# A change to a kernel

A Trainium2 kernel in raw Bass. Each change is traced through the code before it is run; then its result is given, and at the end why.

## The inputs

From the reference program:

~~~python
kernel_name = 'mk_lm_tower_d1_tok_ids1024_r4_8096b7'
~~~

The reference program's inputs, by name, type and shape:

~~~text
x: int32 [32, 128]
L0_tok_emb_W: float32 [256, 64]
L0_tok_emb_b: float32 [256]
L0_tok_Wq: float32 [256, 256]
L0_tok_bq: float32 [256]
L0_tok_Wk: float32 [256, 256]
L0_tok_bk: float32 [256]
L0_tok_Wv: float32 [256, 256]
L0_tok_bv: float32 [256]
L0_tok_Wo: float32 [256, 256]
L0_tok_bo: float32 [256]
L0_attn_Wq: float32 [256, 256]
L0_attn_Wk: float32 [256, 256]
L0_attn_Wv: float32 [256, 256]
L0_attn_Wbeta: float32 [256, 16]
L0_attn_Wg: float32 [256, 256]
L0_attn_Wout: float32 [256, 256]
L0_attn_ln_g: float32 [256]
L0_attn_ln_b: float32 [256]
L0_ffn_gate_w: float32 [32, 256]
L0_ffn_gate_b: float32 [32]
L0_ffn_w1: float32 [32, 257, 1024]
L0_ffn_w2: float32 [32, 1025, 256]
~~~

## The kernel

This version passes the check below. Parts that the changes do not touch are left out, as marked.

~~~python
import concourse.bass as bass
from concourse import mybir
from contextlib import ExitStack
F32 = mybir.dt.float32
I32 = mybir.dt.int32
ALU = mybir.AluOpType
ACT = mybir.ActivationFunctionType
AX = mybir.AxisListType
P = 128
B, T = 32, 128
E, C = 256, 64
H, D = 16, 16
X, HID, TOPK = 32, 1024, 8
KT = E // P
PAIRS = B // 2
HP = H // 2
GB = P // H
QB = P // X
QUADS = B // QB
NPROJ = 4 * E + H
HT = HID // P
EPS = 1e-5
BIG = 1e30
START = 16
class Chain:
    def __init__(self, eng, sem):
        self.eng, self.sem, self.base, self.k, self.i, self.per, self.first = eng, sem, 0, 0, None, 0, 0
# ... lines 28 to 31 left out
    def link(self, ins):
        self.k += 1
        ins.then_inc(self.sem, 1)
        self.eng.wait_ge(self.sem, self.value())
# ... lines 36 to 38 left out
        assert self.k == self.per, (self.k, self.per)
        self.base, self.k, self.i = self.base + (end - self.first) * self.per, 0, None
def tower(nc, a, out):
    with ExitStack() as life:
        sems = {}
        fresh = []
        def sem(name):
            assert name not in sems, name
            sems[name] = life.enter_context(nc.semaphore(name))
            if "chain" not in name:
                fresh.append(sems[name])
            return sems[name]
        def sb(ctx, name, shape, dt=F32, side=None):
            return ctx.enter_context(nc.sbuf_tensor(name, shape, dt, **({"side": side} if side else {})))
        def pb(ctx, name, width):
            return ctx.enter_context(nc.psum_tensor(name, [P, width], F32))
        def start(sp):
            for s in fresh:
                sp.sem_inc(s, START)
            fresh.clear()
        m = {"start": start, "vch": Chain(nc.vector, sem("v_chain")), "pch": Chain(nc.gpsimd, sem("p_chain"))}
        m["rec_out"] = nc.dram_tensor("rec_out", [B, E, T], F32, kind="Internal").ap()
        m["ident"] = sb(life, "ident", [P, P])
        m["mhalf"] = sb(life, "mhalf", [P, PAIRS])
        for name, shape in (("ln_gb", [P, 2, KT]), ("gb", [P, 1])):
            m[name] = sb(life, name, shape)
        pair_tab = sb(life, "pair_tab", [P, PAIRS, 2, E], side="right")
        late = sb(life, "late", [P, QB * HID], side="right")
        misc = sb(life, "misc", [P, HID], side="right")
        m["h_tab"], m["g_tab"] = pair_tab[:, :, 0], pair_tab[:, :, 1]
        m["onehot"] = late[:, 0:PAIRS * T].rearrange("p (r t) -> p r t", t=T)
        m["ao"] = [late[:, PAIRS * T + i * HID:PAIRS * T + (i + 1) * HID].rearrange("p (j k t) -> p j k t", k=KT, t=T)
                   for i in range(2)]
        m["w_out"] = misc[:, 0:KT * E].rearrange("p (k e) -> p k e", k=KT)
        m["gw"] = misc[0:X, KT * E:KT * E + E]
        m["sel"] = misc[:, 768:896].rearrange("p (q c) -> p q c", c=32)
        m["same_half"] = misc[:, 896:1024]
        for name, shape in (("cnt", [P, PAIRS]), ("stats6", [P, PAIRS, 6])):
            m[name] = sb(life, name, shape, side="right")
        held = life.enter_context(ExitStack())
        m["w_all"] = sb(held, "w_all", [P, KT, NPROJ])
        with ExitStack() as front:
            token_attention(nc, a, m, sem, lambda n, s, d=F32: sb(front, n, s, d))
        m["tab"] = sb(held, "tab", [P, PAIRS, 4, E])
        for name, shape in (("newton", [P, 4 * H]), ("norm2", [P, 2, 2 * H]), ("rnorm", [P, 2, 2 * H]),
                            ("sq", [P, 2, 2 * H, D]), ("beta", [P, PAIRS, H])):
            m[name] = sb(held, name, shape)
        with ExitStack() as front:
            recurrent_inputs(nc, a, m, sem, lambda n, s, d=F32: sb(front, n, s, d))
        with ExitStack() as mid:
            recurrence(nc, a, m, sem, lambda n, s, d=F32: sb(mid, n, s, d), lambda n, w: pb(mid, n, w))
        held.close()
        for name, shape in (("h2", [P, B, E]), ("picked", [P, QUADS, T]), ("merged", [P, KT, X, B]),
                            ("zy", [P, 3 * HID]), ("early", [P, 5, QB, HID])):
            m[name] = sb(life, name, shape)
        rows = pair_tab[:].rearrange("p (s j r) w e -> p s j (r w e)", s=2, j=QB)
# ... lines 95 to 100 stand in the diff
            recurrent_outputs(nc, a, m, sem, lambda n, s, d=F32: sb(mid, n, s, d))
        with ExitStack() as last:
            experts(nc, a, m, sem, lambda n, s, d=F32: sb(last, n, s, d), out)
def row_statistics(nc, ch, six, mean, var, tmp, eps):
    nc.vector.tensor_tensor(tmp, six[:, :, 1], six[:, :, 4], ALU.subtract)
    nc.vector.tensor_tensor(mean, six[:, :, 1], six[:, :, 4], ALU.add)
    ch.link(nc.vector.tensor_tensor(var, six[:, :, 2], six[:, :, 5], ALU.add))
    nc.vector.scalar_tensor_tensor(tmp, tmp, 0.25, tmp, ALU.mult, ALU.mult)
    nc.vector.tensor_scalar(mean, mean, 0.5, None, ALU.mult)
    ch.link(nc.vector.tensor_scalar(var, var, 1.0 / E, eps, ALU.mult, ALU.add))
    return nc.vector.tensor_tensor(var, var, tmp, ALU.add)
def inverse_root(nc, ch, x, y, t):
    ch.link(nc.vector.tensor_scalar(t.bitcast(I32), x.bitcast(I32), 1, None, ALU.logical_shift_right))
    ch.link(nc.vector.tensor_scalar(y.bitcast(I32), t.bitcast(I32), -1.0, float(0x5F3759DF), ALU.mult, ALU.add))
    for _ in range(3):
        ch.link(nc.vector.scalar_tensor_tensor(t, y, -0.5, y, ALU.mult, ALU.mult))
        ch.link(nc.vector.tensor_tensor(t, t, x, ALU.mult))
        ch.link(nc.vector.scalar_tensor_tensor(y, t, 1.5, y, ALU.add, ALU.mult))
def bcast_rows(vec, parts=P):
    return vec.partition_broadcast(parts)
def token_attention(nc, a, m, sem, sb):
    ident, onehot, h_tab = m["ident"], m["onehot"], m["h_tab"]
    emb_w = sb("emb_w", [P, KT, C])
    emb_bc = sb("emb_bc", [P, KT])
    w_nat = sb("w_nat", [P, 4, KT, E])
    w_t = sb("w_t", [P, 4, KT, E])
    bqk = sb("bqk", [P, 2, KT])
    bq_s = sb("bq_s", [P, KT])
    bv_b, bo_b = sb("bv_b", [P, E]), sb("bo_b", [P, E])
    tok = sb("tok", [P, PAIRS, T], I32)
    cid = sb("cid", [P, 1])
    col_head = sb("col_head", [P, GB])
    row_half = sb("row_half", [P, 2])
    ident64 = sb("ident64", [P, C])
    cnt, stats6, same_half = m["cnt"], m["stats6"], m["same_half"]
    cnt1, absent = sb("cnt1", [P, PAIRS]), sb("absent", [P, PAIRS])
    log_diag = sb("log_diag", [P, PAIRS, C])
    logc = sb("logc", [P, PAIRS, C])
    emb_t = sb("emb_t", [P, KT, P])
    q_t = sb("q_t", [P, KT, P])
    k_heads = sb("k_heads", [P, KT, GB, C])
    v_tab = sb("v_tab", [P, E])
    v_pair = sb("v_pair", [P, HP, 2, D])
    base = sb("base", [P, E])
    score = sb("score", [P, H, C])
    with ExitStack() as ctx:
        ps = [ctx.enter_context(nc.psum_tensor(f"s_ps{i}", [P, 512], F32)) for i in range(8)]
        block = ctx.enter_context(nc.Block())
        ld_w = [sem(f"ld_w{n}") for n in range(4)]
        ld_e, ld_bq, ld_bv, ld_x = (sem(n) for n in ("ld_e", "ld_bq", "ld_bv", "ld_x"))
        id_ok, bq_ok, masks, w_tp, w_cp = (sem(n) for n in ("id_ok", "bq_ok", "masks", "w_tp", "w_cp"))
        emb_ok, q_mm, q_ok, k_ok = (sem(n) for n in ("emb_ok", "q_mm", "q_ok", "k_ok"))
        s_mm, e_tp, c_dg, c_mm, c1_ok, ln_ok = (sem(n) for n in ("s_mm", "e_tp", "c_dg", "c_mm", "c1_ok", "ln_ok"))
        def weights(eng, n):
            w = ("L0_tok_Wq", "L0_tok_Wk", "L0_tok_Wv", "L0_tok_Wo")[n]
            eng.dma_start(w_nat[:, n], a[w].rearrange("(k p) i -> p k i", p=P)).then_inc(ld_w[n], 16)
        @block.sync
        def _(sp):
            for n in range(2):
                weights(sp, n)
            for s in range(2):
                src = a["x"].rearrange("(s r) t -> s (r t)", s=2)[s]
                sp.dma_start(tok[s * C:(s + 1) * C].rearrange("p r t -> p (r t)"), src.partition_broadcast(C))\
                    .then_inc(ld_x, 16)
            for n in range(2, 4):
                weights(sp, n)
        @block.scalar
        def _(act):
# ... lines 169 to 196 left out
            for k in range(2):
                act.wait_ge(c_mm, START + k + 1)
                nc.scalar.copy(logc[:, k * PAIRS // 2:(k + 1) * PAIRS // 2], ps[6 + k][:].rearrange("p (r c) -> p r c", c=C))
            copy_scores(1)
        @block.gpsimd
        def _(pool):
# ... lines 203 to 222 left out
            nc.gpsimd.tensor_tensor(ident64[:], ident[:, 0:C], ident[:, C:P], ALU.add).then_inc(masks, 1)
# ... lines 224 to 229 left out
        def _(dve):
            ch = m["vch"]
            dve.wait_ge(ld_e, START + 32)
            for k in range(KT):
                for s in range(2):
                    last = nc.vector.tensor_scalar(emb_t[:, k, s * C:(s + 1) * C], emb_w[:, k], emb_bc[:, k:k + 1],
                                                   None, ALU.add)
# ... lines 237 to 243 left out
            def keys(k):
                nc.vector.scalar_tensor_tensor(k_heads[:, k], ps[1][:, k * C:(k + 1) * C].unsqueeze(1)
                                               .broadcast_to([P, GB, C]), bqk[:, 1, k:k + 1],
                                               col_head[:].unsqueeze(2).broadcast_to([P, GB, C]), ALU.add, ALU.mult)\
# ... lines 248 to 252 left out
            ch.link(nc.vector.scalar_tensor_tensor(cnt1[:], absent[:], BIG, cnt1[:], ALU.mult, ALU.add))
            nc.vector.tensor_tensor(log_diag[:], ident64[:].unsqueeze(1).broadcast_to([P, PAIRS, C]),
                                    cnt1[:].unsqueeze(2).broadcast_to([P, PAIRS, C]), ALU.mult).then_inc(c_dg, 1)
# ... lines 256 to 258 left out
            ch.link(nc.vector.tensor_tensor(v_tab[:], ps[5][:, 0:E], bv_b[:], ALU.add))
# ... lines 260 to 262 left out
            ch.link(nc.vector.tensor_tensor(base[:], ps[5][:, E:2 * E], bo_b[:], ALU.add))
        @block.tensor
        def _(pe):
# ... lines 266 to 304 left out
            for k in range(2):
                nc.tensor.matmul(ps[6 + k][:], same_half[:],
                                 log_diag[:, k * PAIRS // 2:(k + 1) * PAIRS // 2].rearrange("p r c -> p (r c)"),
                                 start=True, stop=True).then_inc(c_mm, 1)
            scores(1)
    with ExitStack() as ctx:
# ... lines 311 to 327 left out
        def par(name):
            return [sem(f"{name}{i}") for i in range(2)]
# ... lines 330 to 333 left out
        TURNS = PAIRS // 2
# ... lines 335 to 343 left out
        def run(eng, work, enter=None, leave=None):
            prefix = turns(work)
            next(prefix)
            with eng.Fori(2, TURNS) as t:
# ... lines 348 to 355 left out
        ld_a = sem("ld_a")
        m["ld_a"] = ld_a
        @block.sync
        def _(sp):
            m["start"](sp)
            w_all = m["w_all"]
            for n, w in enumerate(("L0_attn_Wq", "L0_attn_Wk", "L0_attn_Wv", "L0_attn_Wg")):
                sp.dma_start(w_all[:, :, n * E:(n + 1) * E], a[w].rearrange("(k p) o -> p k o", p=P)).then_inc(ld_a, 16)
            sp.dma_start(w_all[:, :, 4 * E:], a["L0_attn_Wbeta"].rearrange("(k p) o -> p k o", p=P)).then_inc(ld_a, 16)
        @block.gpsimd
        def _(pool):
            def logits(i, s):
                pool.wait_ge(ex_ok[s], START + i)
                nc.gpsimd.tensor_tensor(logit[s][:], score[:],
                                        logc[:, bass.ds(2 * i + s, 1)].broadcast_to([P, H, C]), ALU.add)\
                    .then_inc(sc_ok[s], 1)
            def partial_sums(i, s):
# ... lines 373 to 375 left out
                nc.gpsimd.tensor_tensor(half[s][:], p[:, :, 0:C // 2], p[:, :, C // 2:], ALU.add).then_inc(hf_ok[s], 1)
# ... lines 377 to 379 left out
                nc.gpsimd.tensor_tensor(quarter[s][:], half[s][:, :, 0:C // 4], half[s][:, :, C // 4:], ALU.add)\
# ... lines 381 to 498 left out
UNITS = PAIRS * UN
TV = 2 * PAIRS
# ... lines 501 to 503 left out
def recurrent_inputs(nc, a, m, sem, sb):
# ... lines 505 to 507 left out
    wn = sb("wn", [P, PAIRS])
    wm = sb("wm", [P, 2, PAIRS])
    dm = sb("dm", [P, PAIRS])
    ex2 = sb("ex2", [P, PAIRS])
    mean_row, var_row = sb("mean_row", [P, PAIRS]), sb("var_row", [P, PAIRS])
    mean_b = sb("mean_b", [P, PAIRS])
    varb = sb("varb", [P, 2, PAIRS])
    rstd = sb("rstd", [P, 2, PAIRS])
    shift_b = sb("shift_b", [P, PAIRS])
    newton, norm2, rnorm, sq, beta = (m[n] for n in ("newton", "norm2", "rnorm", "sq", "beta"))
    with ExitStack() as ctx:
# ... lines 519 to 523 left out
        ps = [ctx.enter_context(nc.psum_tensor(f"st_ps{i}", [P, 512], F32)) for i in range(2)]
# ... lines 525 to 528 left out
        def par(name):
            return [sem(f"{name}{i}") for i in range(2)]
        w_ok, sum_mm, sh_ok, rd_ok = (sem(n) for n in ("w_ok", "sum_mm", "sh_ok", "rd_ok"))
        x_ok, xt_mm, xt_ok, qk_mm, vg_mm, raw_ok, bt_ok, sg_ok, vg_free = (
            par(n) for n in ("x_ok", "xt_mm", "xt_ok", "qk_mm", "vg_mm", "raw_ok", "bt_ok", "sg_ok", "vg_free"))
        TURNS = PAIRS // 2
        @block.sync
        def _(sp):
            m["start"](sp)
        @block.vector
        def _(dve):
# ... lines 540 to 545 left out
            ch.link(nc.vector.tensor_tensor(dm[:], mean_r, ps[0][:, 0:PAIRS], ALU.subtract))
            ch.link(nc.vector.tensor_tensor(ex2[:], dm[:], dm[:], ALU.mult))
            ch.link(nc.vector.tensor_tensor(ex2[:], ex2[:], var_r, ALU.add))
            nc.vector.tensor_tensor(wm[:, 1], wn[:], ex2[:], ALU.mult).then_inc(w_ok, 1)
            nc.vector.tensor_copy(mean_b[:], ps[0][:, 0:PAIRS])
            dve.wait_ge(sum_mm, START + 2)
            ch.link(nc.vector.tensor_scalar(varb[:, 0], ps[1][:, 0:PAIRS], EPS, None, ALU.add))
            ch.link(nc.vector.scalar_tensor_tensor(varb[:, 1], varb[:, 0], EPS, var_r, ALU.mult, ALU.add))
            flat = [v[:].rearrange("p n r -> p (n r)") for v in (varb, rstd)]
            inverse_root(nc, ch, flat[0], flat[1], newton[:, 0:2 * PAIRS])
            nc.vector.scalar_tensor_tensor(shift_b[:], mean_b[:], -1.0, rstd[:, 0], ALU.mult, ALU.mult)\
                .then_inc(sh_ok, 1)
            def rows(i, s):
# ... lines 559 to 578 left out
            def step(i, ahead=True):
                for s in range(2):
                    values(i, s)
                    if ahead:
                        rows(i + 2, s)
# ... lines 584 to 588 left out
            for i in range(2):
                for s in range(2):
                    rows(i, s)
# ... lines 592 to 633 left out
        def _(pe):
            for n in range(2):
                pe.wait_ge(w_ok, START + n + 1)
                nc.tensor.matmul(ps[n][:, 0:PAIRS], same_half[:], wm[:, n], start=True, stop=True).then_inc(sum_mm, 1)
# ... lines 638 to 692 left out
def recurrence(nc, a, m, sem, sb, pb):
# ... lines 694 to 707 left out
    TURNS = PAIRS // 2
    with ExitStack() as ctx:
        block = ctx.enter_context(nc.Block())
        (k_ok, st_ok, q_mm, q_ok, x_mm, u_mm, a_ok, t_dve, t_pool, t_act, sc_ok, rd_ok, sm_ok, oe_ok) = (
            sem(n) for n in ("rk_ok", "rst_ok", "rq_mm", "rq_ok", "rx_mm", "ru_mm", "ra_ok", "rt_dve", "rt_pool",
                             "rt_act", "rsc_ok", "rrd_ok", "rsm_ok", "roe_ok"))
        o_st = [sem(f"rec_st{k}") for k in range(KT)]
        o_w, o_ld = sem("o_w"), [sem(f"o_ld{i}") for i in range(2)]
        m["o_st"], m["o_w"], m["o_ld"] = o_st, o_w, o_ld
        @block.sync
        def _(sp):
            m["start"](sp)
            dst = rec_out.rearrange("(i b r) (k m j) t -> i r k j m b t", b=2, r=2, k=KT, j=IB)
            def store(i, w):
                v = 4 * i + w
                sp.wait_ge(oe_ok, START + v + 1)
                for ii in range(IB):
                    sp.dma_start(dst[bass.ds(i, 1), w // 2, w % 2, ii].rearrange("o m b t -> (o m) b t"),
                                 osb[w % 2][32 * ii:32 * ii + 32]).then_inc(o_st[w % 2], 16)
            load_output_constants(sp, a, m, o_w)
            for q in range(2):
                for w in range(4):
                    store(q, w)
                for k in range(KT):
                    sp.wait_ge(o_st[k], START + 64 * 2 * (q + 1))
                load_quad(sp, m, q)
# ... lines 734 to 767 left out
        def _(act):
# ... lines 769 to 795 left out
            def mirror(i, n):
                x = Unit(i, n)
                act.wait_ge(t_dve, START + 3 * x.v + 1)
                rows = xtab[x.k][:].rearrange("p i (h j) -> p i h j", j=D)
                nc.scalar.copy(rows[:, D // 2:, :, 0:D // 2],
                               rows[:, 0:D // 2, :, D // 2:].rearrange("p j h i -> p i h j")).then_inc(t_act, 1)
# ... lines 802 to 823 left out
        def _(dve):
# ... lines 825 to 836 left out
            def scan(i, n):
# ... lines 838 to 841 left out
                nc.vector.tensor_tensor_scan(state[n % 4][:], fac[n % 2][:], ps_u[n % 2][:], 0.0, ALU.mult, ALU.add)\
# ... lines 843 to 853 left out
            for s in range(2):
                last = class_rows(nc, ch, m, PAIRS - 2 + s, s)
# ... lines 856 to 860 left out
        def _(pe):
# ... lines 862 to 867 left out
            def expand(dst, col, stationary, pos):
                last = None
                for b in range(2):
                    rows = slice(b * C, (b + 1) * C)
                    last = nc.tensor.matmul(dst[:, b * 512 + col * T:b * 512 + (col + 1) * T], stationary[rows],
                                            pos[rows], start=True, stop=True)
# ... lines 874 to 940 left out
def table_views(m, dst, x, which, half):
    rows = slice(half * D // 2, (half + 1) * D // 2)
    feat = m["tab"][:, bass.ds(x.pair, 1), 2 + which, x.k * P:(x.k + 1) * P].rearrange("p o (h i) -> p i (o h)", i=D)
    return (dst[x.k][:, rows].rearrange("p i (h j) -> p i h j", j=D),
            feat[:, rows].unsqueeze(3).broadcast_to([P, D // 2, HB, D]))
def load_output_constants(eng, a, m, done):
    eng.dma_start(m["w_out"][:], a["L0_attn_Wout"].rearrange("(k p) o -> p k o", p=P)).then_inc(done, 16)
    for n, w in enumerate(("L0_attn_ln_g", "L0_attn_ln_b")):
        eng.dma_start(m["ln_gb"][:, n], a[w].rearrange("(k p) -> p k", p=P), allow_slow_non_contiguous=True)\
            .then_inc(done, 16)
    eng.dma_start(m["gw"][:], a["L0_ffn_gate_w"]).then_inc(done, 16)
    for j in range(QB):
        eng.dma_start(m["gb"][j * X:(j + 1) * X], a["L0_ffn_gate_b"].unsqueeze(1)).then_inc(done, 16)
def load_quad(eng, m, i):
    eng.dma_start(m["ao"][i % 2][:].rearrange("p j k t -> p (j k) t"),
                  m["rec_out"][QB * i:QB * (i + 1)].rearrange("b (k p) t -> p (b k) t", p=P)).then_inc(m["o_ld"][i % 2], 16)
def recurrent_outputs(nc, a, m, sem, sb):
    ident, onehot, h_tab, g_tab, mhalf, ao = m["ident"], m["onehot"], m["h_tab"], m["g_tab"], m["mhalf"], m["ao"]
    h2, picked, merged = m["h2"], m["picked"], m["merged"]
# ... lines 960 to 962 left out
    mv = sb("mv_q", [P, 2, QB, 2])
    ve = sb("ve_q", [P, 2, QB])
    rs = sb("rs_q", [P, 2, QB])
    neg, shift = sb("neg_q", [P, QB]), sb("shift_q", [P, QB])
    idle = sb("idle", [P, TOPK])
    z = m["zy"][:, 0:HID].rearrange("p (j e) -> p j e", e=E)
    y_t = [m["zy"][:, (i + 1) * HID:(i + 2) * HID].rearrange("p (s k q t) -> p s k q t", s=2, k=KT, q=2)
           for i in range(2)]
    x2 = [sb(f"x2_{i}", [P, QB, E]) for i in range(2)]
    x2_t = sb("x2_t", [P, KT, QB, T])
    lg = sb("lg_q", [P, T])
    nmx = sb("nmx", [P, 1])
    den = sb("den", [P, 1])
    rden = sb("rden_q", [P, 1])
    pr = sb("pr", [P, T])
    top8 = sb("top8", [P, TOPK])
    rep = sb("rep", [P, T])
    pm_t = sb("pm_t", [P, P])
    msb = sb("msb", [P, E])
    with ExitStack() as ctx:
        ps_a = ctx.enter_context(nc.psum_tensor("pq_a", [P, QB, E], F32))
        ps_z = ctx.enter_context(nc.psum_tensor("pq_z", [P, KT, QB, T], F32))
        ps_h = ctx.enter_context(nc.psum_tensor("pq_h", [P, 2, 512], F32))
        ps_l = ctx.enter_context(nc.psum_tensor("pq_l", [P, 512], F32))
        ps_m = ctx.enter_context(nc.psum_tensor("pq_m", [P, 512], F32))
        names = ("o_gwt", "o_gwt_ok", "o_at", "o_bn", "o_pow", "o_zn", "o_zt", "o_ev", "o_gt", "o_y", "o_h", "o_hc",
                 "o_bn2", "o_pow2", "o_x", "o_xt", "o_xtok", "o_lg", "o_nm", "o_ex", "o_pm", "o_pt", "o_ptok", "o_mm",
                 "o_mmc", "o_mt", "o_mc")
        (o_gwt, o_gwt_ok, o_at, o_bn, o_pow, o_zn, o_zt, o_ev, o_gt, o_y, o_h, o_hc, o_bn2, o_pow2, o_x, o_xt, o_xtok,
         o_lg, o_nm, o_ex, o_pm, o_pt, o_ptok, o_mm, o_mmc, o_mt, o_mc) = (sem(n) for n in names)
        o_ld, o_w, o_st, wt = m["o_ld"], m["o_w"], m["o_st"], m["wt"]
        pch, ch = m["pch"], m["vch"]
        def each_step(work, end=QUADS + 2):
            for t in range(-3, end):
                work(t, lambda q: 0 <= q < QUADS)
        block = ctx.enter_context(nc.Block())
        @block.sync
        def _(sp):
            m["start"](sp)
            m["last_store"]()
            for k in range(KT):
                sp.wait_ge(o_st[k], START + 64 * PAIRS)
            def load(q):
                sp.wait_ge(o_at, START + q - 1)
                load_quad(sp, m, q)
            for q in range(2, 4):
                load(q)
            for n in range(2):
                wt.load_all(sp, n)
            load(4)
            for n in range(2, 4):
                wt.load_all(sp, n)
            load(5)
# ... lines 1016 to 1027 stand in the diff
            def first_root(q):
                pool.wait_ge(o_bn, START + q + 1)
                pool.wait_ge(o_zn, START + q)
                pch.link(nc.gpsimd.tensor_tensor(rs[:, 0], ve[:, 0], mhalf[:, 0:QB], ALU.pow))
                nc.gpsimd.tensor_tensor(shift[:], neg[:], rs[:, 0], ALU.mult).then_inc(o_pow, 1)
            def second_root(q):
                pool.wait_ge(o_bn2, START + q + 1)
                nc.gpsimd.tensor_tensor(rs[:, 1], ve[:, 1], mhalf[:, 0:QB], ALU.pow).then_inc(o_pow2, 1)
            def work(t, live):
                if live(t):
                    second_root(t)
                if live(t + 3):
                    first_root(t + 3)
            each_step(work)
        @block.scalar
        def _(act):
            def copy_picks(q):
                act.wait_ge(o_pt, START + q + 1)
                nc.scalar.copy(pm_t[:], ps_m[:, 0:P]).then_inc(o_ptok, 1)
            def copy_sums(q):
                act.wait_ge(o_mm, START + q + 1)
                nc.scalar.copy(msb[:], ps_m[:, 0:E]).then_inc(o_mmc, 1)
            def copy_merged(q):
                act.wait_ge(o_mt, START + q + 1)
                nc.scalar.copy(merged[:, :, :, QB * q:QB * (q + 1)],
                               ps_m[:, E:2 * E].rearrange("p (k j x) -> p k x j", k=KT, j=QB)).then_inc(o_mc, 1)
            def copy_x2(q):
                act.wait_ge(o_xt, START + q + 1)
                act.wait_ge(o_lg, START + q)
                nc.scalar.copy(x2_t[:].rearrange("p k j t -> p (k j t)"), ps_z[:].rearrange("p k j t -> p (k j t)"))\
                    .then_inc(o_xtok, 1)
            def normalise(q):
                act.wait_ge(o_pow, START + q + 1)
                act.wait_ge(o_zt, START + q)
                for j in range(QB):
                    last = nc.scalar.activation(z[:, j], ps_a[:, j], ACT.Identity, bias=shift[:, j:j + 1],
                                                scale=rs[:, 0, j:j + 1])
                last.then_inc(o_zn, 1)
            def exponential(q):
                act.wait_ge(o_nm, START + q + 1)
                nc.scalar.activation(pr[:], lg[:], ACT.Exp, bias=nmx[:, 0:1], scale=1.0, accum_out=den[:, 0:1])\
                    .then_inc(o_ex, 1)
            def copy_h2(q):
                act.wait_ge(o_h, START + q + 1)
                nc.scalar.copy(h2[:, QB * q:QB * (q + 1)].rearrange("p j e -> p (j e)"),
                               ps_h[:].rearrange("p s n -> p (s n)")).then_inc(o_hc, 1)
            def scale_rows(q):
                act.wait_ge(o_zt, START + q + 1)
                act.wait_ge(o_h, START + max(q - 1, 0))
                for k in range(KT):
                    last = nc.scalar.activation(y_t[q % 2][:, :, k].rearrange("p s q t -> p s (q t)"),
                                                ps_z[:, k].rearrange("p (s q) t -> p s (q t)", s=2), ACT.Identity,
                                                bias=ln_gb[:, 1, k:k + 1], scale=ln_gb[:, 0, k:k + 1])
                last.then_inc(o_ev, 1)
# ... lines 1082 to 1104 left out
        def _(dve):
# ... lines 1106 to 1112 left out
            def input_statistics(q):
# ... lines 1114 to 1117 left out
                nc.vector.tensor_scalar(ve[:, 0], mv[:, 0, :, 1], EPS, None, ALU.add).then_inc(o_bn, 1)
            def h2_statistics(q):
                dve.wait_ge(o_hc, START + q + 1)
                statistics(h2[:, QB * q:QB * (q + 1)], 1)
                nc.vector.tensor_scalar(ve[:, 1], mv[:, 1, :, 1], EPS, None, ALU.add).then_inc(o_bn2, 1)
            def normalise_h2(q):
                dve.wait_ge(o_pow2, START + q + 1)
                dve.wait_ge(o_mm, START + q - 1)
                for j in range(QB):
                    last = nc.vector.tensor_scalar(x2[q % 2][:, j], h2[:, QB * q + j], mv[:, 1, j, 0:1], rs[:, 1, j:j + 1],
                                                   ALU.subtract, ALU.mult)
                last.then_inc(o_x, 1)
# ... lines 1130 to 1134 left out
            def softmax_input(q):
                dve.wait_ge(o_lg, START + q + 1)
                ch.link(nc.vector.tensor_scalar(lg[:], ps_l[:, 0:T], gb[:, 0:1], None, ALU.add))
                nc.vector.tensor_reduce(nmx[:], lg[:], AX.X, ALU.max, negate=True).then_inc(o_nm, 1)
            def pick(q):
# ... lines 1140 to 1146 left out
                nc.vector.scalar_tensor_tensor(picked[:, q], rep[:], 0.0, pr[:], ALU.is_lt, ALU.mult).then_inc(o_pm, 1)
# ... lines 1148 to 1169 left out
        def _(pe):
# ... lines 1171 to 1189 left out
            def transpose_x2(q):
                pe.wait_ge(o_x, START + q + 1)
# ... lines 1192 to 1196 left out
            def project(q, half):
# ... lines 1198 to 1203 left out
                for s in range(2):
                    rows = slice(s * C, (s + 1) * C)
                    last = nc.tensor.matmul(ps_h[:, s, cols], onehot[rows, 2 * q + half], h_tab[rows, 2 * q + half],
# ... lines 1207 to 1217 left out
            def gates(q):
                pe.wait_ge(o_hc, START + q)
                for k in range(KT):
                    for pp in range(2):
                        for s in range(2):
                            rows = slice(s * C, (s + 1) * C)
                            at = (2 * k + pp) * T
                            last = nc.tensor.matmul(ps_h[:, s, at:at + T], g_tab[rows, 2 * q + pp, k * P:(k + 1) * P],
                                                    onehot[rows, 2 * q + pp], start=True, stop=True)
# ... lines 1227 to 1234 left out
            def transpose_picks(q):
                pe.wait_ge(o_pm, START + q + 1)
                pe.wait_ge(o_mc, START + q)
                nc.tensor.transpose(ps_m[:, 0:P], picked[:, q], ident[:]).then_inc(o_pt, 1)
# ... lines 1239 to 1250 left out
                    transpose_sums(t - 2)
                if live(t + 1):
                    project(t + 1, 0)
                if live(t + 2):
                    transpose_z(t + 2)
                if live(t + 3):
                    transpose_in(t + 3)
                if live(t - 1):
                    transpose_picks(t - 1)
                if live(t + 1):
                    project(t + 1, 1)
            pe.wait_ge(o_w, START + 16 * 8)
            for k in range(KT):
                last = nc.tensor.transpose(ps_l[:, k * X:(k + 1) * X], gw[:, k * P:(k + 1) * P], ident[0:X, 0:X])
            last.then_inc(o_gwt, 1)
            each_step(work, QUADS - 1)
            transpose_x2(QUADS - 2)
            merge(QUADS - 3)
            logits(QUADS - 2)
            transpose_sums(QUADS - 3)
            transpose_x2(QUADS - 1)
            transpose_picks(QUADS - 2)
            logits(QUADS - 1)
            merge(QUADS - 2)
            transpose_sums(QUADS - 2)
            transpose_picks(QUADS - 1)
            merge(QUADS - 1)
            transpose_sums(QUADS - 1)
def expert_halves():
    return [(layer, g, h) for g in range(X // QB) for layer in (1, 2) for h in range(2)]
class Slots:
    def __init__(self, a, blocks, sems):
        self.a, self.blocks, self.sems = a, blocks, sems
        self.order = expert_halves()
        self.at = {key: n for n, key in enumerate(self.order)}
        self.counts = [START] * len(blocks)
        self.landed = {}
    def source(self, n):
        layer, g, h = self.order[n]
        if layer == 1:
            return self.a["L0_ffn_w1"][QB * g:QB * (g + 1), 0:E].rearrange("x (p k) n -> k p x n", k=KT)[h]
        return self.a["L0_ffn_w2"][QB * g:QB * (g + 1), 0:HID].rearrange("x (p h n) e -> h p x (n e)", h=2, n=HT // 2)[h]
    def block(self, n, j, cols):
        j0, ap = next((j0, ap) for j0, ap in reversed(self.blocks[n % len(self.blocks)]) if j0 <= j)
        return ap[:, j - j0, cols]
    def transfer(self, eng, n, j0, j1, cols=slice(0, HID)):
        first, ap = next((f, ap) for f, ap in reversed(self.blocks[n % len(self.blocks)]) if f <= j0)
        return eng.dma_start(ap[:, j0 - first:j1 - first, cols], self.source(n)[:, j0:j1, cols])
    def load(self, eng, n, j0, j1, cols=slice(0, HID)):
        s = n % len(self.blocks)
        self.counts[s] += 16
        self.landed[n] = self.counts[s]
        self.transfer(eng, n, j0, j1, cols).then_inc(self.sems[s], 16)
    def load_all(self, eng, n):
        starts = [f for f, _ in self.blocks[n % len(self.blocks)]] + [QB]
        for j0, j1 in zip(starts, starts[1:]):
            self.load(eng, n, j0, j1)
    def wait(self, eng, n):
        eng.wait_ge(self.sems[n % len(self.blocks)], self.landed[n])
def experts(nc, a, m, sem, sb, out):
    ident, merged, h2, picked = m["ident"], m["merged"], m["h2"], m["picked"]
    wt, late = m["wt"], m["stored"]
    bias = sb("bias", [2 * X, HID])
    b1, b2 = bias[0:X], bias[X:2 * X, 0:E]
    sel = [sb(f"sel{s}", [2 * X, QB, B]) for s in range(2)]
    hg = sb("hg", [P, HID])
    h_t = sb("h_t", [P, HT, P])
    eo = sb("eo", [P, E])
    at_row, at_expert = sb("at_row", [P, B]), sb("at_expert", [P, X])
    spread = sb("spread", [P, QUADS * P + X])
    oq = late[:, 0:QUADS * E].rearrange("p (q e) -> p q e", e=E)
# ... lines 1322 to 1327 stand in the diff
        ps_1 = ps[:, 4:6].rearrange("p n c -> p (n c)")
        ps_t = ps[:, 4:6].rearrange("p n (h q) -> p (n h) q", q=P)
        ps_2 = ps[:, 6].rearrange("p (s e) -> p s e", e=E)
        ps_p = ps[:, 7, 0:E]
        ps_q = [ps[:, 4 * s:4 * s + 4] for s in range(2)]
        block = ctx.enter_context(nc.Block())
        wbias, wt_done, sel_ok, h1_mm, gl, ht, htok, eo_ok = (
            sem(n) for n in ("wbias", "wt_done", "sel_ok", "h1_mm", "gl", "ht", "htok", "eo_ok"))
        row_ok, sp_mm, pick_mm, rows_mm, f_mm, f_add = (
            sem(n) for n in ("row_ok", "sp_mm", "pick_mm", "rows_mm", "z_mm", "z_add"))
        f_out = [sem(f"z_out{s}") for s in range(2)]
        SPREAD, STRIP, PICKS, SUMS, ROWS = range(START + 1, START + 6)
        dst = out.rearrange("(s q p) t e -> q s t p e", s=2, p=2)
# ... lines 1341 to 1348 stand in the diff
        def _(act):
            def selections(g):
                if g > 1:
                    after(act, 2, g - 2, 1)
                for lo in (0, X):
                    last = nc.scalar.copy(sel[g % 2][lo:lo + X], ident[lo:lo + X, lo + QB * g:lo + QB * (g + 1)]
                                          .unsqueeze(2).broadcast_to([X, QB, B]))
                last.then_inc(sel_ok, 1)
            def hidden(g):
                act.wait_ge(h1_mm, START + g + 1)
                act.wait_ge(ht, START + 2 * g)
                nc.scalar.activation(hg[:], ps_1, ACT.Gelu).then_inc(gl, 1)
            act.dma_start(b1, a["L0_ffn_w1"][:, E]).then_inc(wbias, 16)
            act.dma_start(b2, a["L0_ffn_w2"][:, HID]).then_inc(wbias, 16)
            selections(0)
            selections(1)
            nc.scalar.preload_act_table(ACT.Gelu)
            for g in range(GROUPS):
                hidden(g)
                if g + 2 < GROUPS:
                    selections(g + 2)
            store_rows(act, 1)
        @block.sync
        def _(sp):
            m["start"](sp)
# ... lines 1374 to 1379 stand in the diff
            ch = m["vch"]
            blocks = ident[:].rearrange("p (x b) -> p x b", b=B)
            nc.vector.memset(at_expert[:], 0.0)
            nc.vector.memset(spread[:, QUADS * P:], 0.0)
            ch.link(nc.vector.reduce_sum(at_row[:], blocks.rearrange("p x b -> p b x"), AX.X))
            ch.link(nc.vector.reduce_sum(at_expert[:, X - QB:X], blocks, AX.X))
            nc.vector.tensor_tensor(spread[:, 0:QUADS * P].rearrange("p (q j x) -> p q j x", q=QUADS, j=QB),
                                    at_row[:].rearrange("p (q j) -> p q j", j=QB).unsqueeze(3)
                                    .broadcast_to([P, QUADS, QB, X]),
                                    at_expert[:].unsqueeze(1).unsqueeze(1).broadcast_to([P, QUADS, QB, X]), ALU.mult)\
                .then_inc(row_ok, 1)
            def hidden(g, h):
                dve.wait_ge(ht, START + 2 * g + h + 1)
                half = slice(h * HT // 2, (h + 1) * HT // 2)
                nc.vector.tensor_copy(h_t[:, half], ps_t[:, half]).then_inc(htok, 1)
            def results(g):
                after(dve, 2, g, 1)
                if g > 0:
                    dve.wait_ge(sp_mm, START + g)
                nc.vector.tensor_copy(eo[:], ps_2[:, g % 2]).then_inc(eo_ok, 1)
            for g in range(GROUPS):
                for h in range(2):
                    hidden(g, h)
                if g == GROUPS - 1:
                    dve.wait_ge(sp_mm, START + GROUPS - 1)
                    nc.vector.tensor_copy(oq, ps_s).then_inc(row_ok, 1)
                results(g)
                if g == GROUPS - 3:
                    ch.link(nc.vector.memset(strip, 0.0))
                    nc.vector.tensor_copy(by_row, ident[:].rearrange("p (n j) -> p j n", j=QB))
                    nc.vector.tensor_copy(strip.rearrange("p (x q) -> p q x", q=QUADS)[:, QUADS - 1, 0:QB],
                                          at_row[:, X - QB:X]).then_inc(row_ok, 1)
                    dve.wait_ge(pick_mm, START + 1)
# ... lines 1413 to 1422 stand in the diff
                if g > 0:
                    pe.wait_ge(htok, START + 2 * g)
                for k in range(KT):
                    n_half = wt.at[1, g, k]
                    wt.wait(pe, n_half)
                    for n in range(2):
                        cols = slice(n * 512, (n + 1) * 512)
                        for j in range(QB):
                            last = nc.tensor.matmul(ps_1[j * B:(j + 1) * B, cols], merged[:, k, QB * g + j],
                                                    wt.block(n_half, j, cols), start=k == 0, stop=False,
                                                    skip_group_check=True)
                    last.then_inc(wt_done, 1)
                if g == 0:
                    pe.wait_ge(wbias, START + 32)
                pe.wait_ge(sel_ok, START + g + 1)
                for n in range(2):
                    cols = slice(n * 512, (n + 1) * 512)
                    last = nc.tensor.matmul(ps_1[:, cols], sel[g % 2][0:X].rearrange("x j b -> x (j b)"), b1[:, cols],
                                            start=False, stop=True, skip_group_check=True)
                last.then_inc(h1_mm, 1)
            def transpose_hidden(g):
                pe.wait_ge(gl, START + g + 1)
                for h in range(2):
                    for n in range(h * HT // 2, (h + 1) * HT // 2):
                        last = nc.tensor.transpose(ps_t[:, n], hg[:].rearrange("q (p n) -> q n p", n=HT)[:, n], ident[:])
                    last.then_inc(ht, 1)
            def second_layer(g):
                if g > 1:
                    pe.wait_ge(eo_ok, START + g - 1)
                nc.tensor.matmul(ps_2[:, g % 2], sel[g % 2][X:2 * X].rearrange("x j b -> x (j b)"), b2,
                                 start=True, stop=False, skip_group_check=True)
                for n in range(HT):
                    h, at = divmod(n, HT // 2)
                    n_half = wt.at[2, g, h]
                    if at == 0:
                        wt.wait(pe, n_half)
                        pe.wait_ge(htok, START + 2 * g + h + 1)
                    for j in range(QB):
                        last = nc.tensor.matmul(ps_2[j * B:(j + 1) * B, g % 2], h_t[:, n, j * B:(j + 1) * B],
                                                wt.block(n_half, j, slice(at * E, (at + 1) * E)),
                                                start=False, stop=n == HT - 1, skip_group_check=True)
                    if at == HT // 2 - 1:
                        last.then_inc(wt_done, 1)
            def spread_rows(g):
                pe.wait_ge(row_ok, SPREAD)
                pe.wait_ge(eo_ok, START + g + 1)
                for q in range(QUADS):
                    at = q * P + X - QB * (g + 1)
                    last = nc.tensor.matmul(ps_s[:, q], spread[:, at:at + P], eo[:], start=g == 0 and q % 2 == 0, stop=g == GROUPS - 2,
                                            skip_group_check=True)
                last.then_inc(sp_mm, 1)
            def picks_of_last():
                pe.wait_ge(row_ok, STRIP)
                for q in range(QUADS):
                    at = QUADS - 1 - q
                    for j in range(QB):
                        rows = slice(j * X, (j + 1) * X)
                        last = nc.tensor.matmul(ps_t[rows, q], strip[rows, at:at + X], picked[rows, q],
                                                start=True, stop=True)
                last.then_inc(pick_mm, 1)
                pe.wait_ge(row_ok, PICKS)
            def rows_of_last():
                pe.wait_ge(eo_ok, START + GROUPS)
                for j in range(QB):
# ... lines 1487 to 1502 stand in the diff
                first_layer(g)
                if g > 0:
                    spread_rows(g - 1)
                transpose_hidden(g)
                second_layer(g)
                if g == GROUPS - 3:
                    picks_of_last()
            pe.wait_ge(row_ok, SUMS)
            output_stored(0)
            rows_of_last()
            pe.wait_ge(row_ok, ROWS)
            output_last(0)
            for q in range(1, QUADS):
                output_stored(q)
                output_last(q)
_INS = ["x", "L0_tok_emb_W", "L0_tok_emb_b", "L0_tok_Wq", "L0_tok_bq", "L0_tok_Wk", "L0_tok_bk", "L0_tok_Wv",
        "L0_tok_bv", "L0_tok_Wo", "L0_tok_bo", "L0_attn_Wq", "L0_attn_Wk", "L0_attn_Wv", "L0_attn_Wbeta",
        "L0_attn_Wg", "L0_attn_Wout", "L0_attn_ln_g", "L0_attn_ln_b", "L0_ffn_gate_w", "L0_ffn_gate_b",
        "L0_ffn_w1", "L0_ffn_w2"]
def kernel(**inputs):
    import numpy as _np
    import concourse.bacc as _bacc
    from concourse import mybir as _mybir
    from concourse.bass_utils import run_bass_kernel_spmd as _run
    nc = _bacc.Bacc("TRN2", target_bir_lowering=False, num_devices=1)
    arrays, args = {}, {}
    for name in _INS:
        v = _np.ascontiguousarray(inputs[name])
        arrays[f"in_{name}"] = v
        args[name] = nc.dram_tensor(f"in_{name}", v.shape, _mybir.dt.from_np(v.dtype), kind="ExternalInput").ap()
    out = nc.dram_tensor("out_dram", (B, T, E), _mybir.dt.float32, kind="ExternalOutput").ap()
    tower(nc, args, out)
    r = _run(nc, [arrays], core_ids=[0])
    return r.results[0]["out_dram"]
~~~

## The check

Each version is built for the chip and then run in the instruction-level simulator with its race detector on. The run must end, and the outputs must be finite and agree with the reference within bounds. A version can fail by a data race, a semaphore race, a deadlock, NaN or inf, wrong values, a read of memory that it has not written, or a refusal by the build. The simulator fills memory that was never written with NaN and refuses most reads of bytes that still belong to an earlier tile. The race detector takes semaphore waits and drains, with what follows from them, as order. Queue order serves between TensorE's matmuls and transposes, except in the row-tile case below; on another engine it does not order a compute instruction's write after an earlier compute instruction's read, whatever the distance. It also counts as data races, when nothing orders them, two engines on one PSUM bank and 32-partition quadrant, reads included; two matmuls from different row tiles of one tiling mode into one bank and quadrant; and two Pool instructions in which different Q7 cores both read or both write the same 16 partitions, the cores being counted from each operand's start partition. A wait on an engine's compute instruction covers its earlier compute instructions. Most reads of SBUF or PSUM bytes last written under another tensor's name are refused, padding included.

## Change 1, to the kernel above

~~~diff
--- before.py
+++ after.py
@@ -95,6 +95,11 @@
         blocks = [[(0, m["early"][:, n])] for n in range(5)] + [[(0, rows[:, n])] for n in range(2)]
         blocks += [[(0, late[:].rearrange("p (j n) -> p j n", j=QB))],
                    [(0, m["zy"][:].rearrange("p (j n) -> p j n", j=QB - 1)), (QB - 1, misc[:].unsqueeze(1))]]
+        m["kept"] = [m["h2"][:, B // 2 * i:B // 2 * (i + 1)].rearrange("p (j r) e -> p j (r e)", j=QB) for i in range(1)]
+        m["h2_keep"] = [nc.dram_tensor(f"h2_keep{i}", [QB, P, HID], F32, kind="Internal").ap().rearrange("j p n -> p j n")
+                        for i in range(1)]
+        m["h2_st"], m["h2_ld"] = ([sem(f"{w}{i}") for i in range(1)] for w in ("h2_st", "h2_ld"))
+        blocks += [[(0, kept)] for kept in m["kept"]]
         m["wt"] = Slots(a, blocks, [sem(f"wt_ld{n}") for n in range(len(blocks))])
         m["stored"] = pair_tab[:, 0:PAIRS // 2].rearrange("p r w e -> p (r w e)")
         with ExitStack() as mid:
@@ -1016,12 +1021,21 @@
             wt.load_all(sp, 4)
             for q in range(6, QUADS):
                 load(q)
+            def keep_rows(i):
+                sp.wait_ge(o_hc, START + QUADS // 2 * (i + 1))
+                sp.dma_start(m["h2_keep"][i], m["kept"][i]).then_inc(m["h2_st"][i], 16)
+            def load_over_rows(i):
+                sp.wait_ge(o_x, START + QUADS // 2 * (i + 1))
+                sp.wait_ge(m["h2_st"][i], START + 16)
+                wt.load_all(sp, 9 + i)
             sp.wait_ge(o_h, START + QUADS // 2)
             wt.load_all(sp, 5)
+            keep_rows(0)
+            load_over_rows(0)
             for j in range(QB):
                 sp.wait_ge(o_h, START + QUADS // 2 + j + 1)
                 wt.load(sp, 6, j, j + 1)
-            for n in range(7, len(wt.blocks)):
+            for n in range(7, 9):
                 wt.load_all(sp, n)
         @block.gpsimd
         def _(pool):
@@ -1322,6 +1336,7 @@
     last_picks = late[:, QUADS * E:QUADS * (E + T)].rearrange("p (q t) -> p q t", t=T)
     last_rows, by_row, strip = (late[:, lo:lo + n] for lo, n in ((3072, E), (3328, P), (3456, QUADS + X)))
     GROUPS = X // QB
+    FINAL = [(q + QUADS // 2) % QUADS for q in range(QUADS)]
     with ExitStack() as ctx:
         ps = ctx.enter_context(nc.psum_tensor("ps_e", [P, 8, 512], F32))
         ps_s = ps[:, 0:4].rearrange("p n (q e) -> p (n q) e", e=E)
@@ -1341,8 +1356,8 @@
         def after(eng, layer, g, h):
             eng.wait_ge(wt_done, START + wt.at[layer, g, h] + 1)
         def store_rows(eng, s):
-            for q in range(QUADS):
-                eng.wait_ge(f_add, START + q + 1)
+            for n, q in enumerate(FINAL):
+                eng.wait_ge(f_add, START + n + 1)
                 eng.dma_start(dst[q, s], h2[:, QB * q + 2 * s:QB * q + 2 * s + 2]).then_inc(f_out[s], 16)
             eng.wait_ge(f_out[s], START + 16 * QUADS)
         @block.scalar
@@ -1374,6 +1389,8 @@
             for n in range(len(wt.blocks), len(wt.order)):
                 sp.wait_ge(wt_done, START + n - len(wt.blocks) + 1)
                 wt.load_all(sp, n)
+            wt.wait(sp, len(wt.order) - 1)
+            sp.dma_start(m["kept"][0], m["h2_keep"][0]).then_inc(m["h2_ld"][0], 16)
             store_rows(sp, 0)
         @block.vector
         def _(dve):
@@ -1413,10 +1430,12 @@
                     nc.vector.tensor_copy(last_picks, ps_t).then_inc(row_ok, 1)
             dve.wait_ge(rows_mm, START + 1)
             nc.vector.tensor_copy(last_rows, ps_p).then_inc(row_ok, 1)
-            for q in range(QUADS):
-                dve.wait_ge(f_mm, START + q + 1)
+            for n, q in enumerate(FINAL):
+                dve.wait_ge(f_mm, START + n + 1)
+                if n == QUADS // 2:
+                    dve.wait_ge(m["h2_ld"][0], START + 16)
                 rows = h2[:, QB * q:QB * (q + 1)]
-                nc.vector.tensor_tensor(rows, ps_q[q % 2][:, :, 0:E], rows, ALU.add).then_inc(f_add, 1)
+                nc.vector.tensor_tensor(rows, ps_q[n % 2][:, :, 0:E], rows, ALU.add).then_inc(f_add, 1)
         @block.tensor
         def _(pe):
             def first_layer(g):
@@ -1487,16 +1506,18 @@
                     last = nc.tensor.matmul(ps_p[j * X:(j + 1) * X], by_row[:, j * X:(j + 1) * X], eo[:],
                                             start=True, stop=True)
                 last.then_inc(rows_mm, 1)
-            def output_stored(q):
-                if q > 1:
-                    pe.wait_ge(f_add, START + q - 1)
+            def output_stored(n):
+                q = FINAL[n]
+                if n > 1:
+                    pe.wait_ge(f_add, START + n - 1)
                 for j in range(QB):
                     rows = slice(j * X, (j + 1) * X)
-                    nc.tensor.matmul(ps_q[q % 2][:, j, 0:E], picked[rows, q], oq[rows, q], start=True, stop=False)
-            def output_last(q):
+                    nc.tensor.matmul(ps_q[n % 2][:, j, 0:E], picked[rows, q], oq[rows, q], start=True, stop=False)
+            def output_last(n):
+                q = FINAL[n]
                 for j in range(QB):
                     rows = slice(j * X, (j + 1) * X)
-                    last = nc.tensor.matmul(ps_q[q % 2][:, j, 0:E], last_picks[rows, q], last_rows[rows],
+                    last = nc.tensor.matmul(ps_q[n % 2][:, j, 0:E], last_picks[rows, q], last_rows[rows],
                                             start=False, stop=True)
                 last.then_inc(f_mm, 1)
             for g in range(GROUPS):
~~~

### Trace

1. The diff, in order.
 - Hunk 1 (tower): `kept` is a view of `h2[:, 0:16]` as [128, 4, 1024]. Adds DRAM `h2_keep0`, semaphores `h2_st0` and `h2_ld0`, and one more weight block, which also makes `wt_ld9`.
 - Hunk 2 (SP queue of `recurrent_outputs`): `keep_rows(0)` stores the h2 rows to DRAM, and `load_over_rows(0)` loads half 9 over them. The tail loop becomes `range(7, 9)`.
 - Hunk 3: `FINAL`, an order of the eight quads.
 - Hunk 4: `store_rows` follows `FINAL`.
 - Hunk 5 (SP queue of `experts`): after the weight loop, `wt.wait(sp, len(wt.order) - 1)`, then a restore DMA from `h2_keep` into `kept`.
 - Hunk 6 (DVE): final adds follow `FINAL`, with a wait on `h2_ld` at n = 4; the PSUM index becomes `n % 2`.
 - Hunk 7 (PE): `output_stored` and `output_last` take n and look up q.

2. Names, shapes and space. `B // 2 * 0 : B // 2 * 1` gives rows 0 to 15. The split `(j r)` with j = 4 gives r = 4, so (r e) = 4 × 256 = 1024 = HID. The DRAM view [4, 128, 1024] rearranged to "p j n" is [128, 4, 1024], the same shape. `h2` is allocated in the loop just above the block list. No SBUF is added, and the view keeps the tensor name `h2`. The operand checks close here.

3. Semaphore start values. `sem(...)` puts the three new ones in `fresh`, and `m["start"](sp)` opens the next SP program, that of `recurrent_outputs`. All three therefore gain 16 before their first DMA increment on that queue. `Slots.counts` starts at START, so block 9 is consistent: half 9 lands at 32. The wait `START + 16` on `h2_st` is one DMA's full increment, as it is on `h2_ld`.

4. Does the save read finished rows? `copy_h2(q)` writes `h2[:, 4q:4q+4]` and increments `o_hc` once. The wait is `o_hc >= START + QUADS // 2 * (i + 1)` = START + 4, which means q = 0 to 3 are copied. Rows 0 to 15 are exactly those quads. Later copies write rows 16 to 31. Closed by the `o_hc` wait.

5. Does the load of half 9 overwrite rows still in use? It waits `o_x >= START + 4`, which `normalise_h2(3)` gives as its last DVE instruction. The DVE statistics of q = 0 to 3 precede that. The save's own read of SBUF is closed by `sp.wait_ge(m["h2_st"][i], START + 16)`, and the full count means the DMA has landed, as the Trainium skill's DMA page says. The body of `merge` is left out. The wait of `normalise_h2` on `o_mm` before rewriting `x2` shows `x2` as an operand there, and no printed instruction reads h2 rows 0 to 15 later in this phase.

6. Could these SP waits hang? SP has issued `load(6)` and `load(7)` before them, so all inputs of the quad loop are on their way. `normalise_h2(3)` needs `o_pow2` and `o_mm >= START + 2`, neither of which comes from SP. No printed wait in this phase needs a weight half. The later `o_h` waits are met by PE without SP. No cycle appears.

7. Weight slots in `experts`. Blocks now number 5 + 2 + 1 + 1 + 1 = 10, and `expert_halves()` gives 8 × 2 × 2 = 32 entries. Half n uses slot n % 10. Initially halves 0 to 9 are loaded (0 to 5, then 9, then 6, 7 and 8). Half 9 being issued before 6 does not matter: `landed` is per half and the semaphore per slot. The loop runs n = 10 to 31:
 - n = 10 waits `wt_done >= START + 1`, meaning half 0 is read, and loads slot 0.
 - n = 19 waits START + 10, half 9 read, and loads slot 9, the h2 rows.
 - n = 29 waits START + 20, half 19 read, and loads slot 9 again.
 - n = 31 waits START + 22, half 21 read, and loads slot 1.
 PE increments `wt_done` in the same order as `wt.order`: two in `first_layer(g)`, two in `second_layer(g)`. Reuse inside the loop is ordered.

8. The restore. The lines are `wt.wait(sp, len(wt.order) - 1)` and then `sp.dma_start(m["kept"][0], m["h2_keep"][0])`. The question is who last uses the bytes of `kept`. Slot 9's last tenant is half 29, which is (g = 7, layer 1, h = 1). PE reads it in `first_layer(7)` with k = 1, through `wt.block(n_half, j, cols)`, and reports it by the thirtieth `wt_done` increment, START + 30. The highest `wt_done` value SP has waited for is START + 22, in the n = 31 trip. The added wait is on `sems[31 % 10]` = `wt_ld1`, which says that half 31 has landed in slot 1 and says nothing about PE reaching half 29.

9. Can that wait imply PE progress by another path? Half 31's load is released by half 21 being read, which is (5, 1, 1), in `first_layer(5)`. PE still has `second_layer(5)`, groups 6 and 7 ahead at that release. The loads of 28 to 31 wait for nothing of group 7. So the order known to SP before the restore ends at half 21 plus the landing of 31. The matmuls reading half 29 have no edge to the restore.

10. The other side of the same bytes: the load of half 29 increments `wt_ld9`, and SP never waits for that value; only PE does, through `wt.wait(pe, 29)`. The restore is ordered after that load's write by the wait for half 31's full count, a later load on the same SP queue and the same engines. One issuing queue alone does not help: the Trainium skill's DMA page says two DMAs through the same engine are not ordered and that completion must be waited on through the first one's own semaphore. A DMA write to rows 0 to 15 of `h2` against PE reads is left open.

11. The final phase. `FINAL` = [4, 5, 6, 7, 0, 1, 2, 3], and `FINAL[n] % 2` equals n % 2, so the PSUM halves alternate as before. At n = 0, q = 4 reads rows 16 to 19, untouched by the weights. At n = 4, q = 0, DVE waits `h2_ld >= START + 16`. At n = 7 that wait still covers q = 3. `output_stored(n)` waits `f_add >= START + n - 1`: for n = 2 that is START + 1, the add of n = 0, which frees ps_q[0]. `store_rows` waits `f_add >= START + n + 1` and stores the matching q. The consumer side of the restore closes by these lines.

12. Weighing. Save, reload, semaphores and final order hold. The restore in step 8 lacks any edge after PE's use of half 29. This gap stands on every schedule, since no wait or drain orders the restore after those reads. If the restore really lands early, layer 1 of group 7 would multiply by h2 values, giving wrong numbers, but the unordered access would be met first. The forecast is a data race on rows 0 to 15 of `h2`.

Verdict before the run: it fails with a data race (chance of passing: 4 in 100).

### Result

The version failed with a data race.

~~~text
RaceCondition: Single-core race (core 0)
WRITE(pair_tab) without proper synchronization with prior op WRITE(pair_tab) that updates wt_ld5 to 64, but this WRITE only waited on wt_ld5 >= 48. The prior op is SDMA packets on HWDGE queue of SP (qSPDynamicHW) engines 0,1,2,3,4,5,6,7,8,9,10,11,12,13,14,15 (#186 on engine 0).
Prior Instruction I-5444 :  SP DMACopy wait:S[wt_done]>=32 out=[dt.float32@pair_tab_set:[[8192, 128], [1024, 4], [1, 1024]]] in=[dt.float32@in_L0_ffn_w1_set+6317056:[[2048, 128], [263168, 4], [1, 1024]]] queue=qSPDynamicHW mode=Copy oob_is_err=True cce_op=AluOpType.bypass single_packet=False ant_dge_precooked=True  update:S[wt_ld5]+=16
Current Instruction I-5527 : DVE Memset out=[dt.float32@pair_tab_set+3456:[[8192, 128], [1, 40]]] mode=Const constant=0  update:S[v_chain]++1
~~~

## Trying a fix

The prior op is SP's load of half 25: its wt_done>=32 wait is START + 16, and it lifts wt_ld5 to 64. The current op is DVE's memset of `strip`, columns 3456 to 3495 of `m["stored"]`, which is slot 5's `pair_tab` bytes. With nine blocks slot 5 ended with half 23, which `results(5)` covers by waiting for START + 24. The added `blocks +=` line makes ten: slot 5 now holds 5, 15, 25, and half 25 belongs to group 6. The scratch needs a slot finished by group 5: only 2 and 3 qualify, ending with 22 and 23. Moving it to `early[:, 3]` leaves the load order alone. Separately, steps 8 and 9 rightly found the restore unordered after PE's reads of half 29; it needs START + 30.

~~~diff
--- before.py
+++ after.py
@@ -102,5 +102,5 @@
         blocks += [[(0, kept)] for kept in m["kept"]]
         m["wt"] = Slots(a, blocks, [sem(f"wt_ld{n}") for n in range(len(blocks))])
-        m["stored"] = pair_tab[:, 0:PAIRS // 2].rearrange("p r w e -> p (r w e)")
+        m["stored"] = m["early"][:, 3].rearrange("p j n -> p (j n)")
         with ExitStack() as mid:
             recurrent_outputs(nc, a, m, sem, lambda n, s, d=F32: sb(mid, n, s, d))
@@ -1390,5 +1390,5 @@
                 sp.wait_ge(wt_done, START + n - len(wt.blocks) + 1)
                 wt.load_all(sp, n)
-            wt.wait(sp, len(wt.order) - 1)
+            after(sp, 1, GROUPS - 1, 1)
             sp.dma_start(m["kept"][0], m["h2_keep"][0]).then_inc(m["h2_ld"][0], 16)
             store_rows(sp, 0)
~~~

Slot 3 holds halves 3, 13, 23, so the wait of `results(5)` covers its last load and PE's reads before any scratch write. The view keeps 4096 columns. The restore now follows PE's thirtieth `wt_done` increment, and so half 29's landing too. SP has issued all loads by then, so no cycle appears. The remaining risk is a reader of `h2` rows 0 to 15 or of `m["stored"]` in left-out lines, which looks small. Chance of passing: 90 in 100.

The patched version passed the check.

The run confirms that the two edits together pass; the patched version was not run on a chip. Moving the scratch to `early[:, 3]` cures the reported race. The `after` line replaces a wait on the wrong half and orders the restore behind PE's reads of half 29. No run reported that second gap or tested its hunk alone, so its need rests on the code.

## Why change 1 failed

The deciding rule is that half n sits in slot n modulo the block count, from `self.blocks[n % len(self.blocks)]`; one more block therefore changes the last tenant of old slots too. Before the change, the wait in `results(5)` covered the last tenant of the scratch bytes.

A chip would be harmed: `picks_of_last` waits for the tables before `first_layer(6)` reads the slot, so either the weights or the tables are overwritten.

The trace in hindsight. The forecast had the right class of failure but not the reported cause. Step 7 decided it. Its "Reuse inside the loop is ordered" is true between successive halves of a slot, but false for slot 5's bytes as a whole, where the tables are written too: the step ran through slots 0, 1 and 9 and did not ask what else lives in the other slots' bytes. Step 12's "The forecast is a data race on rows 0 to 15 of `h2`" is false for the report, which names `pair_tab`.

Steps 8 and 9 found a second gap, which holds by the code, though no run shows it: SP waits for at most START + 22, and PE's reads of half 29 need START + 30. Step 5 partly rested on the omitted body of `merge`.

To carry over. When a change alters the number of blocks in a rotating pool, recompute the last tenant of every slot, and check each one against other uses of the same bytes, such as tables kept in a slot that the old count left free.
